# First raw-Bass version of the two-layer pre-norm GNN: per-engine programs, hand-placed semaphores, and dynamic loops over sorted edge groups

A Trainium2 kernel in raw Bass, reviewed for correctness before it was run.

## The reference

~~~python
import numpy as np
import jax
import jax.numpy as jnp
def _softmax(x, axis=-1):
    return jax.nn.softmax(x, axis=axis)
def _gelu(x):
    return jax.nn.gelu(x, approximate=True)
def _silu(x):
    return jax.nn.silu(x)
def _sigmoid(x):
    return jax.nn.sigmoid(x)
def _layernorm(x, axis=-1, eps=1e-05):
    m = jnp.mean(x, axis=axis, keepdims=True)
    v = jnp.var(x, axis=axis, keepdims=True)
    return (x - m) / jnp.sqrt(v + eps)
def _scatter_add(tgt, idx, src, axis=0):
    return tgt.at[idx].add(src)
def _segment_sum(src, seg, n):
    return jax.ops.segment_sum(src, seg, n)
kernel_name = 'mk_gnn_preln_d2_gnn_r8_678772'
def setup_inputs(seed: int=0):
    np.random.seed(seed)
    _w = jnp.asarray
    def _rec_inputs():
        import jax
        import jax.numpy as jnp
        _gk = jax.random.key(seed)
        x = -0.0001006 + 1 * jax.random.normal(jax.random.fold_in(_gk, 1), (6250, 96), jnp.float32)
        src = jax.random.randint(jax.random.fold_in(_gk, 2), (200000,), 0, 6250, jnp.int32)
        dst = jnp.minimum((6250 * jax.random.uniform(jax.random.fold_in(_gk, 3), (200000,)) ** 2.0).astype(jnp.int32), 49999)
        _o = jnp.argsort(dst, stable=True)
        src = src[_o]
        dst = dst[_o]
        edge_attr_17 = jax.random.uniform(jax.random.fold_in(_gk, 11), (200000, 17), jnp.float32, 0.0, 1)
        return (x, src, dst, edge_attr_17)
    x, src, dst, edge_attr_17 = _rec_inputs()
    def _L0_gnn_setup():
        import jax, jax.numpy as jnp
        import numpy as np
        N = 6250
        E = 100000
        D = 96
        ED = 17
        key = jax.random.key(seed)
        ks = jax.random.split(key, 12)
        x = jax.random.normal(ks[0], (N, D), dtype=jnp.float32)
        edge_index = jax.random.randint(ks[1], (2, E), 0, N, dtype=jnp.int64)
        edge_attr = jax.random.uniform(ks[2], (E, ED), dtype=jnp.float32)
        s = 1.0 / np.sqrt(ED)
        W1 = jax.random.uniform(ks[3], (D, ED), jnp.float32, -s, s)
        b1 = jax.random.uniform(ks[4], (D,), jnp.float32, -s, s)
        s = 1.0 / np.sqrt(D)
        W2 = jax.random.uniform(ks[5], (D, D), jnp.float32, -s, s)
        b2 = jax.random.uniform(ks[6], (D,), jnp.float32, -s, s)
        Ws = jax.random.uniform(ks[7], (D, D), jnp.float32, -s, s)
        bs = jax.random.uniform(ks[8], (D,), jnp.float32, -s, s)
        Wn = jax.random.uniform(ks[9], (D, D), jnp.float32, -s, s)
        bn = jax.random.uniform(ks[10], (D,), jnp.float32, -s, s)
        return {'x': x, 'edge_index': edge_index, 'edge_attr': edge_attr, 'W1': W1, 'b1': b1, 'W2': W2, 'b2': b2, 'Ws': Ws, 'bs': bs, 'Wn': Wn, 'bn': bn}
    _L0_gnn_all = _L0_gnn_setup()
    _L0_gnn_in = {k: v for k, v in _L0_gnn_all.items() if k in ('W1', 'b1', 'W2', 'b2', 'Ws', 'bs', 'Wn', 'bn')}
    del _L0_gnn_all
    def _L1_gnn_setup():
        import jax, jax.numpy as jnp
        import numpy as np
        N_NODES = 6250
        N_EDGES = 100000
        D_IN = 96
        D_OUT = 96
        key = jax.random.key(seed)
        k1, k2, k3, k4 = jax.random.split(key, 4)
        x = jax.random.normal(k1, (N_NODES, D_IN), dtype=jnp.float32)
        edge_index = jax.random.randint(k2, (2, N_EDGES), 0, N_NODES, dtype=jnp.int64)
        W = jax.random.normal(k3, (D_IN, D_OUT), dtype=jnp.float32) * (1.0 / np.sqrt(D_IN))
        b = jax.random.normal(k4, (D_OUT,), dtype=jnp.float32) * 0.01
        return {'x': x, 'edge_index': edge_index, 'W': W, 'b': b}
    _L1_gnn_all = _L1_gnn_setup()
    _L1_gnn_in = {k: v for k, v in _L1_gnn_all.items() if k in ('W', 'b')}
    del _L1_gnn_all
    return {'x': x, 'src': src, 'dst': dst, 'edge_attr_17': edge_attr_17, 'L0_gnn_W1': _L0_gnn_in['W1'], 'L0_gnn_b1': _L0_gnn_in['b1'], 'L0_gnn_W2': _L0_gnn_in['W2'], 'L0_gnn_b2': _L0_gnn_in['b2'], 'L0_gnn_Ws': _L0_gnn_in['Ws'], 'L0_gnn_bs': _L0_gnn_in['bs'], 'L0_gnn_Wn': _L0_gnn_in['Wn'], 'L0_gnn_bn': _L0_gnn_in['bn'], 'L1_gnn_W': _L1_gnn_in['W'], 'L1_gnn_b': _L1_gnn_in['b']}
def reference(x, src, dst, edge_attr_17, L0_gnn_W1, L0_gnn_b1, L0_gnn_W2, L0_gnn_b2, L0_gnn_Ws, L0_gnn_bs, L0_gnn_Wn, L0_gnn_bn, L1_gnn_W, L1_gnn_b):
    import jax
    import jax.numpy as jnp
    def _L0_gnn_ref(x, edge_index, edge_attr, W1, b1, W2, b2, Ws, bs, Wn, bn):
        import jax, jax.numpy as jnp
        import numpy as np
        N = 6250
        E = 100000
        D = 96
        ED = 17
        src, dst = (edge_index[0], edge_index[1])
        h = jax.nn.relu(edge_attr @ W1.T + b1)
        w = h @ W2.T + b2
        msg = w * x[src]
        agg = jax.ops.segment_sum(msg, dst, num_segments=x.shape[0])
        return jax.nn.relu(x @ Ws.T + bs + agg @ Wn.T + bn)
    def _L1_gnn_ref(x, edge_index, W, b):
        import jax, jax.numpy as jnp
        import numpy as np
        N_NODES = 6250
        N_EDGES = 100000
        D_IN = 96
        D_OUT = 96
        num_nodes = x.shape[0]
        src, dst = (edge_index[0], edge_index[1])
        messages = x[src] @ W + b
        out = jax.ops.segment_sum(messages, dst, num_segments=num_nodes)
        deg = jax.ops.segment_sum(jnp.ones((dst.shape[0],), dtype=x.dtype), dst, num_segments=num_nodes)
        deg = jnp.clip(deg, 1.0, None)
        return out / deg[:, None]
    edge_index = jnp.stack([src, dst])
    h = jnp.maximum(_layernorm(x, axis=-1), 0.0)
    x = x + _L0_gnn_ref(h, edge_index, edge_attr_17, L0_gnn_W1, L0_gnn_b1, L0_gnn_W2, L0_gnn_b2, L0_gnn_Ws, L0_gnn_bs, L0_gnn_Wn, L0_gnn_bn)
    h = jnp.maximum(_layernorm(x, axis=-1), 0.0)
    x = x + _L1_gnn_ref(h, edge_index, L1_gnn_W, L1_gnn_b)
    return x
_drawn_inputs = setup_inputs
def setup_inputs(seed=0):
    import zlib
    import numpy as np
    out = dict(_drawn_inputs(seed))
    spreads = {}
    factors = {'L1_gnn_b': 8.0}
    for name, (base, spread) in spreads.items():
        noise = np.random.default_rng([zlib.crc32(name.encode()), seed]).standard_normal(out[name].shape)
        drawn = base * np.exp(spread * noise) if base else spread * noise
        out[name] = jnp.asarray(drawn.astype(out[name].dtype))
    for name, factor in factors.items():
        out[name] = (out[name] * factor).astype(out[name].dtype)
    return out
~~~

## The kernel

A first version; none has passed the check yet.

The kernel runs both graph layers on one core. Node features stay in SBUF, normalised rows go to a DRAM table, and rows are gathered per edge in groups of 1024. Because the destinations are sorted, each group touches a short run of 128-node blocks; the kernel computes that run on chip and does the segment sum as one-hot matmuls into PSUM. A ones column carries the biases and the degree. Semaphores with initial credits let loading, gathering, the edge MLP and the aggregation overlap.

~~~python
from contextlib import ExitStack
import concourse.bass as bass
from concourse import mybir
F32 = mybir.dt.float32
I32 = mybir.dt.int32
ALU = mybir.AluOpType
ACT = mybir.ActivationFunctionType
AX = mybir.AxisListType
P = 128
N = 6250
E = 200000
D = 96
DE = 17
D1 = D + 1
TILES = -(-N // P)
LAST = N - (TILES - 1) * P
NPAD = TILES * P
J = 8
GE = J * P
GROUPS = -(-E // GE)
EPAD = GROUPS * GE
STEPS = GROUPS // 2
Q = 7
TURNS = TILES // Q
HALF = 512
BP = 98
EPS = 1e-5
assert GROUPS % 2 == 0 and TILES % Q == 0 and GROUPS % BP == 0
def gnn_program(nc, x, src_ids, dst_ids, dst_flat, edge_attr, w1t, b1, w2t, b2, wst, bs, wnt, bn, w, b, out):
    table = [nc.dram_tensor(f"node_table{n}", (NPAD, D1), F32, kind="Internal").ap() for n in range(2)]
    bounds_dram = nc.dram_tensor("bounds_dram", (GROUPS, 2), I32, kind="Internal").ap()
    with ExitStack() as ctx:
        def sb(name, shape, dt=F32):
            return ctx.enter_context(nc.sbuf_tensor(name, shape, dt))
        def sem(name):
            return ctx.enter_context(nc.semaphore(name))
        x_sb = sb("x_sb", [P, TILES, D])
        xc = sb("xc", [P, TILES, D])
        h_sb = sb("h_sb", [P, TILES, D1])
        acc = sb("acc", [P, TILES, D1])
        stat = sb("stat", [P, 4, TILES])
        dst_i = sb("dst_i", [P, GROUPS * J], I32)
        dst_f = sb("dst_f", [P, GROUPS * J])
        dst_b = sb("dst_b", [BP, GROUPS // BP, GE], I32)
        bnd = sb("bnd", [BP, GROUPS // BP, 2], I32)
        bounds = sb("bounds", [1, GROUPS * 2], I32)
        node_no = sb("node_no", [P, NPAD])
        ident = sb("ident", [P, P])
        idx = [sb(f"idx{s}", [P, J], I32) for s in range(2)]
        gat = [sb(f"gat{s}", [P, J, D1]) for s in range(2)]
        ea = [sb(f"ea{s}", [DE, GE]) for s in range(2)]
        hid = sb("hid", [D1, GE])
        msg = sb("msg", [P, J, D])
        onehot = sb("onehot", [P, J, P])
        stage_h = sb("stage_h", [P, Q, D1])
        stage_a = sb("stage_a", [P, Q, D1])
        ht = sb("ht", [D1, Q, P])
        at = sb("at", [D1, Q, P])
        w1t_sb = sb("w1t_sb", [DE, D])
        b1_sb = sb("b1_sb", [D, 1])
        w2t_sb = sb("w2t_sb", [D1, D])
        wst_sb = sb("wst_sb", [D1, D])
        wnt_sb = sb("wnt_sb", [D1, D])
        w_sb = sb("w_sb", [D1, D])
        hid_ps = ctx.enter_context(nc.psum_tensor("hid_ps", [P, 2 * HALF], F32))
        w_ps = ctx.enter_context(nc.psum_tensor("w_ps", [P, J, P], F32))
        agg_ps = ctx.enter_context(nc.psum_tensor("agg_ps", [P, HALF], F32))
        node_ps = ctx.enter_context(nc.psum_tensor("node_ps", [P, J, P], F32))
        ht_ps = hid_ps[:, :].rearrange("p (q n) -> p q n", n=P)
        at_ps = w_ps
        x_zeroed = sem("x_zeroed")
        x_in = sem("x_in")
        dst_in = sem("dst_in")
        dstb_in = sem("dstb_in")
        weights_in = sem("weights_in")
        bounds_out = sem("bounds_out")
        bounds_in = sem("bounds_in")
        pool_consts = sem("pool_consts")
        bounds_ready = sem("bounds_ready")
        ones_ready = sem("ones_ready")
        dve_done = sem("dve_done")
        var_ready = sem("var_ready")
        std_ready = sem("std_ready")
        h_ready = sem("h_ready")
        table_out = sem("table_out")
        idx_in = [sem(f"idx_in{s}") for s in range(2)]
        ea_in = [sem(f"ea_in{s}") for s in range(2)]
        gat_in = [sem(f"gat_in{s}") for s in range(2)]
        gat_free = [sem(f"gat_free{s}") for s in range(2)]
        hid_done = sem("hid_done")
        relu_done = sem("relu_done")
        w_done = sem("w_done")
        msg_done = sem("msg_done")
        onehot_done = sem("onehot_done")
        agg_done = sem("agg_done")
        acc_added = sem("acc_added")
        layer_done = sem("layer_done")
        stage_done = sem("stage_done")
        trans_done = sem("trans_done")
        copied = sem("copied")
        node_done = sem("node_done")
        node_used = sem("node_used")
        out_ready = sem("out_ready")
        out_written = sem("out_written")
        block = ctx.enter_context(nc.Block())
        def nodes(t):
            return t.rearrange("(t p) d -> p t d", p=P)
        @block.sync
        def _(sp):
            sp.wait_ge(x_zeroed, 1)
            sp.dma_start(x_sb[:, 0:TILES - 1, :], nodes(x[0:(TILES - 1) * P, :])).then_inc(x_in, 16)
            sp.dma_start(x_sb[0:LAST, TILES - 1, :], x[(TILES - 1) * P:N, :]).then_inc(x_in, 16)
            sp.dma_start(dst_b[:, :, :], dst_flat.rearrange("(p q e) -> p q e", p=BP, e=GE)).then_inc(dstb_in, 16)
            sp.dma_start(dst_i[:, :], dst_ids).then_inc(dst_in, 16)
            for tile, array in ((w1t_sb[:, :], w1t), (b1_sb[:, :], b1), (w2t_sb[0:D, :], w2t), (w2t_sb[D:D1, :], b2),
                                (wst_sb[0:D, :], wst), (wst_sb[D:D1, :], bs), (wnt_sb[0:D, :], wnt),
                                (wnt_sb[D:D1, :], bn), (w_sb[0:D, :], w), (w_sb[D:D1, :], b)):
                sp.dma_start(tile, array).then_inc(weights_in, 16)
            sp.wait_ge(bounds_ready, 1)
            sp.dma_start(bounds_dram.rearrange("(p q) c -> p q c", p=BP), bnd[:, :, :]).then_inc(bounds_out, 16)
            sp.wait_ge(bounds_out, 16)
            sp.dma_start(bounds[:, :], bounds_dram.rearrange("g c -> (g c)").rearrange("(a n) -> a n", a=1)).then_inc(bounds_in, 16)
            for layer in range(2):
                sp.wait_ge(h_ready, layer + 1)
                sp.dma_start(nodes(table[layer]), h_sb[:, :, :]).then_inc(table_out, 16)
                with sp.Fori(0, STEPS) as it:
                    for s in range(2):
                        g = it * 2 + s
                        if layer == 0:
                            sp.wait_ge(hid_done, g * 2 + 2)
                            sp.dma_start(ea[s][:, :], edge_attr[bass.ds(g, 1), :, :].rearrange("g c e -> (g c) e")).then_inc(ea_in[s], 16)
                        sp.wait_ge(gat_free[s], it + (layer * STEPS + 1))
                        sp.dma_start(idx[s][:, :], src_ids[bass.ds(g, 1), :, :].rearrange("g p j -> (g p) j")).then_inc(idx_in[s], 16)
            sp.wait_ge(out_ready, 1)
            sp.dma_start(nodes(out[0:(TILES - 1) * P, :]), xc[:, 0:TILES - 1, :]).then_inc(out_written, 16)
            sp.dma_start(out[(TILES - 1) * P:N, :], xc[0:LAST, TILES - 1, :]).then_inc(out_written, 16)
            sp.wait_ge(out_written, 32)
        @block.gpsimd
        def _(pool):
            pool.iota(node_no[:, :], [[1, NPAD]], base=0, channel_multiplier=0,
                      allow_small_or_imprecise_dtypes=True).then_inc(pool_consts, 1)
            pool.memset(ident[:, :], 0.0).then_inc(pool_consts, 1)
            pool.wait_ge(pool_consts, 2)
            pool.affine_select(out=ident[:, :], in_=ident[:, :], compare_op=ALU.not_equal, fill=1.0, base=0,
                               pattern=[[-1, P]], channel_multiplier=1).then_inc(pool_consts, 1)
            for s in range(2):
                pool.sem_inc(gat_free[s], 1)
            for layer in range(2):
                pool.wait_ge(table_out, 16 * (layer + 1))
                with pool.Fori(0, STEPS) as it:
                    for s in range(2):
                        pool.wait_ge(gat_free[s], it + (layer * STEPS + 1))
                        pool.nop(nofuse=True)
                        pool.wait_ge(idx_in[s], it * 16 + (16 * layer * STEPS + 16))
                        pool.nop(nofuse=True)
                        for j in range(J):
                            pool.indirect_dma_start(gat[s][:, j, :], None, table[layer],
                                                    bass.IndirectOffsetOnAxis(ap=idx[s][:, j:j + 1], axis=0)).then_inc(gat_in[s], 16)
        @block.scalar
        def _(act):
            act.sem_inc(relu_done, 2)
            def root(n):
                act.wait_ge(var_ready, n + 1)
                nc.scalar.activation(stat[:, 2, :], stat[:, 1, :], ACT.Sqrt).then_inc(std_ready, 1)
            def to_sbuf(turns_before, both):
                with act.Fori(0, TURNS) as it:
                    act.wait_ge(trans_done, it + (turns_before + 1))
                    act.wait_ge(node_done, it + (turns_before + 1))
                    if both:
                        nc.scalar.activation(ht[:, :, :], ht_ps[0:D1, 0:Q, :], ACT.Copy)
                    nc.scalar.activation(at[:, :, :], at_ps[0:D1, 0:Q, :], ACT.Copy).then_inc(copied, 1)
            root(0)
            act.wait_ge(weights_in, 160)
            act.wait_ge(ones_ready, 1)
            with act.Fori(0, GROUPS) as g:
                for half in range(2):
                    act.wait_ge(hid_done, g * 2 + (half + 5))
                    if half == 0:
                        act.wait_ge(w_done, g + 1)
                    cols = slice(half * HALF, (half + 1) * HALF)
                    nc.scalar.activation(hid[0:D, cols], hid_ps[0:D, cols], ACT.Relu, bias=b1_sb[:, :]).then_inc(relu_done, 1)
            to_sbuf(0, True)
            root(1)
            to_sbuf(TURNS, False)
        @block.tensor
        def _(pe):
            pe.sem_inc(hid_done, 4)
            pe.sem_inc(w_done, 1)
            pe.sem_inc(node_done, 1)
            pe.wait_ge(weights_in, 160)
            pe.wait_ge(pool_consts, 3)
            pe.wait_ge(bounds_in, 16)
            pairs = pe.alloc_register("pe_pairs")
            pe.reg_mov(pairs, 0)
            def aggregate(layer, g, rhs, width):
                first = pe.value_load(bounds[0:1, bass.ds(g * 2, 1)], min_val=0, max_val=TILES - 1)
                end = pe.value_load(bounds[0:1, bass.ds(g * 2 + 1, 1)], min_val=1, max_val=TILES)
                with pe.Fori(first, end) as blk:
                    n = pe.snap(pairs)
                    pe.wait_ge(onehot_done, n + 1)
                    pe.wait_ge(acc_added, n + 1)
                    for j in range(J):
                        last = nc.tensor.matmul(agg_ps[:, 0:width], onehot[:, j, :], rhs[:, j, :], start=(j == 0), stop=(j == J - 1))
                    last.then_inc(agg_done, 1)
                    pe.reg_add(pairs, pairs, 1)
            with pe.Fori(0, STEPS) as it:
                for s in range(2):
                    g = it * 2 + s
                    pe.wait_ge(ea_in[s], it * 16 + 16)
                    for half in range(2):
                        pe.wait_ge(relu_done, g * 2 + (half + 1))
                        cols = slice(half * HALF, (half + 1) * HALF)
                        last = nc.tensor.matmul(hid_ps[0:D, cols], w1t_sb[:, :], ea[s][:, cols], start=True, stop=True)
                        last.then_inc(hid_done, 1)
                    pe.wait_ge(msg_done, g + 1)
                    for half in range(2):
                        pe.wait_ge(relu_done, g * 2 + (half + 3))
                        for j in range(half * J // 2, (half + 1) * J // 2):
                            last = nc.tensor.matmul(w_ps[:, j, 0:D], hid[:, j * P:(j + 1) * P], w2t_sb[:, :], start=True, stop=True)
                    last.then_inc(w_done, 1)
                    pe.wait_ge(msg_done, g + 2)
                    aggregate(0, g, msg, D)
            with pe.Fori(0, TURNS) as it:
                pe.wait_ge(stage_done, it + 1)
                for q in range(Q):
                    nc.tensor.transpose(ht_ps[0:D1, q, :], stage_h[:, q, :], ident[:, :])
                    last = nc.tensor.transpose(at_ps[0:D1, q, :], stage_a[:, q, :], ident[:, :])
                last.then_inc(trans_done, 1)
                pe.wait_ge(copied, it + 1)
                pe.wait_ge(node_used, it + 1)
                for q in range(Q):
                    nc.tensor.matmul(node_ps[:, q, 0:D], ht[:, q, :], wst_sb[:, :], start=True, stop=False)
                    last = nc.tensor.matmul(node_ps[:, q, 0:D], at[0:D, q, :], wnt_sb[0:D, :], start=False, stop=True)
                last.then_inc(node_done, 1)
            with pe.Fori(0, STEPS) as it:
                for s in range(2):
                    g = it * 2 + s
                    pe.wait_ge(gat_in[s], it * (16 * J) + (16 * J * (STEPS + 1)))
                    aggregate(1, g, gat[s], D1)
            with pe.Fori(0, TURNS) as it:
                pe.wait_ge(stage_done, it + (TURNS + 1))
                for q in range(Q):
                    last = nc.tensor.transpose(at_ps[0:D1, q, :], stage_a[:, q, :], ident[:, :])
                last.then_inc(trans_done, 1)
                pe.wait_ge(copied, it + (TURNS + 1))
                pe.wait_ge(node_used, it + (TURNS + 1))
                for q in range(Q):
                    last = nc.tensor.matmul(node_ps[:, q, 0:D], at[:, q, :], w_sb[:, :], start=True, stop=True)
                last.then_inc(node_done, 1)
        @block.vector
        def _(dve):
            steps = [0]
            def step(ins):
                steps[0] += 1
                ins.then_inc(dve_done, 1)
                dve.wait_ge(dve_done, steps[0])
            def bcast(a):
                return a.unsqueeze(2).to_broadcast([P, TILES, D])
            def layernorm(n):
                step(nc.vector.reduce_sum(stat[:, 0, :], x_sb[:, :, :], axis=AX.X))
                step(nc.vector.tensor_single_scalar(stat[:, 0, :], stat[:, 0, :], 1.0 / D, ALU.mult))
                step(nc.vector.tensor_tensor(xc[:, :, :], x_sb[:, :, :], bcast(stat[:, 0, :]), ALU.subtract))
                step(nc.vector.tensor_tensor(h_sb[:, :, 0:D], xc[:, :, :], xc[:, :, :], ALU.mult))
                step(nc.vector.reduce_sum(stat[:, 1, :], h_sb[:, :, 0:D], axis=AX.X))
                nc.vector.tensor_scalar(stat[:, 1, :], stat[:, 1, :], 1.0 / D, EPS, ALU.mult, ALU.add).then_inc(var_ready, 1)
                dve.wait_ge(std_ready, n + 1)
                step(nc.vector.reciprocal(stat[:, 3, :], stat[:, 2, :]))
                nc.vector.scalar_tensor_tensor(h_sb[:, :, 0:D], xc[:, :, :], 0.0, bcast(stat[:, 3, :]), ALU.max, ALU.mult).then_inc(h_ready, 1)
            def aggregate(g, pairs, width):
                first = dve.value_load(bounds[0:1, bass.ds(g * 2, 1)], min_val=0, max_val=TILES - 1)
                end = dve.value_load(bounds[0:1, bass.ds(g * 2 + 1, 1)], min_val=1, max_val=TILES)
                ids = dst_f[:, bass.ds(g * J, J)].unsqueeze(2).to_broadcast([P, J, P])
                with dve.Fori(first, end) as blk:
                    n = dve.snap(pairs)
                    nos = node_no[:, bass.ds(blk * P, P)].unsqueeze(1).to_broadcast([P, J, P])
                    nc.vector.tensor_tensor(onehot[:, :, :], nos, ids, ALU.is_equal).then_inc(onehot_done, 1)
                    dve.wait_ge(acc_added, n + 1)
                    dve.wait_ge(agg_done, n + 1)
                    acc_blk = acc[:, bass.ds(blk, 1), 0:width].rearrange("p a d -> p (a d)")
                    nc.vector.tensor_tensor(acc_blk, acc_blk, agg_ps[:, 0:width], ALU.add).then_inc(acc_added, 1)
                    dve.reg_add(pairs, pairs, 1)
            nc.vector.memset(x_sb[:, TILES - 1, :], 0.0).then_inc(x_zeroed, 1)
            nc.vector.memset(hid[D:D1, :], 1.0).then_inc(ones_ready, 1)
            step(nc.vector.memset(h_sb[:, :, D:D1], 1.0))
            nc.vector.memset(acc[:, :, :], 0.0).then_inc(acc_added, 1)
            dve.wait_ge(dstb_in, 16)
            step(nc.vector.tensor_reduce(bnd[:, :, 0], dst_b[:, :, :], axis=AX.X, op=ALU.min))
            step(nc.vector.tensor_reduce(bnd[:, :, 1], dst_b[:, :, :], axis=AX.X, op=ALU.max))
            step(nc.vector.tensor_single_scalar(bnd[:, :, :], bnd[:, :, :], 7, ALU.logical_shift_right))
            nc.vector.tensor_single_scalar(bnd[:, :, 1], bnd[:, :, 1], 1, ALU.add).then_inc(bounds_ready, 1)
            dve.wait_ge(dst_in, 16)
            step(nc.vector.tensor_copy(dst_f[:, :], dst_i[:, :]))
            dve.wait_ge(x_in, 32)
            layernorm(0)
            dve.wait_ge(weights_in, 160)
            step(nc.vector.tensor_tensor(wst_sb[D:D1, :], wst_sb[D:D1, :], wnt_sb[D:D1, :], ALU.add))
            dve.wait_ge(bounds_in, 16)
            dve.wait_ge(pool_consts, 1)
            pairs = dve.alloc_register("dve_pairs")
            dve.reg_mov(pairs, 0)
            dve.sem_inc(msg_done, 1)
            with dve.Fori(0, STEPS) as it:
                for s in range(2):
                    g = it * 2 + s
                    dve.wait_ge(gat_in[s], it * (16 * J) + 16 * J)
                    dve.wait_ge(w_done, g + 2)
                    nc.vector.tensor_tensor(msg[:, :, :], w_ps[:, :, 0:D], gat[s][:, :, 0:D], ALU.mult).then_inc(msg_done, 1)
                    dve.wait_ge(msg_done, g + 2)
                    dve.sem_inc(gat_free[s], 1)
                    aggregate(g, pairs, D)
            n = dve.snap(pairs)
            dve.wait_ge(acc_added, n + 1)
            dve.sem_inc(node_used, 1)
            with dve.Fori(0, TURNS) as it:
                dve.wait_ge(node_done, it + 1)
                nc.vector.tensor_copy(stage_h[:, :, :], h_sb[:, bass.ds(it * Q, Q), :])
                nc.vector.tensor_copy(stage_a[:, :, :], acc[:, bass.ds(it * Q, Q), :]).then_inc(stage_done, 1)
                dve.wait_ge(node_done, it + 2)
                tiles = x_sb[:, bass.ds(it * Q, Q), :]
                nc.vector.scalar_tensor_tensor(tiles, node_ps[:, 0:Q, 0:D], 0.0, tiles, ALU.max, ALU.add).then_inc(node_used, 1)
            dve.wait_ge(node_used, TURNS + 1)
            step(nc.vector.memset(acc[:, :, :], 0.0))
            layernorm(1)
            with dve.Fori(0, STEPS) as it:
                for s in range(2):
                    g = it * 2 + s
                    aggregate(g, pairs, D1)
                    n = dve.snap(pairs)
                    dve.wait_ge(agg_done, n)
                    dve.sem_inc(gat_free[s], 1)
            n = dve.snap(pairs)
            dve.wait_ge(acc_added, n + 1)
            step(nc.vector.tensor_single_scalar(stat[:, 0, :], acc[:, :, D], 1.0, ALU.max))
            step(nc.vector.reciprocal(stat[:, 1, :], stat[:, 0, :]))
            with dve.Fori(0, TURNS) as it:
                dve.wait_ge(node_done, it + (TURNS + 1))
                nc.vector.tensor_copy(stage_a[:, :, :], acc[:, bass.ds(it * Q, Q), :]).then_inc(stage_done, 1)
                dve.wait_ge(node_done, it + (TURNS + 2))
                o = xc[:, bass.ds(it * Q, Q), :]
                r = stat[:, 1, bass.ds(it * Q, Q)].unsqueeze(2).to_broadcast([P, Q, D])
                nc.vector.tensor_tensor(o, node_ps[:, 0:Q, 0:D], r, ALU.mult).then_inc(node_used, 1)
            dve.wait_ge(node_used, 2 * TURNS + 1)
            nc.vector.tensor_tensor(xc[:, :, :], xc[:, :, :], x_sb[:, :, :], ALU.add).then_inc(out_ready, 1)
def kernel(x, src, dst, edge_attr_17, L0_gnn_W1, L0_gnn_b1, L0_gnn_W2, L0_gnn_b2, L0_gnn_Ws, L0_gnn_bs,
           L0_gnn_Wn, L0_gnn_bn, L1_gnn_W, L1_gnn_b):
    import numpy as np
    import concourse.bacc as bacc
    from concourse.bass_utils import run_bass_kernel_spmd
    def padded(a, fill):
        return np.concatenate([np.asarray(a), np.full((EPAD - E, *a.shape[1:]), fill, np.asarray(a).dtype)])
    src_p = padded(src, 0).reshape(GROUPS, J, P)
    dst_p = padded(dst, NPAD - 1)
    ea_p = padded(edge_attr_17, 0).reshape(GROUPS, GE, DE)
    arrays = {
        "x": x,
        "src_ids": src_p.transpose(0, 2, 1),
        "dst_ids": dst_p.reshape(GROUPS * J, P).T,
        "dst_flat": dst_p,
        "edge_attr": ea_p.transpose(0, 2, 1),
        "w1t": np.asarray(L0_gnn_W1).T, "b1": np.asarray(L0_gnn_b1).reshape(D, 1),
        "w2t": np.asarray(L0_gnn_W2).T, "b2": np.asarray(L0_gnn_b2).reshape(1, D),
        "wst": np.asarray(L0_gnn_Ws).T, "bs": np.asarray(L0_gnn_bs).reshape(1, D),
        "wnt": np.asarray(L0_gnn_Wn).T, "bn": np.asarray(L0_gnn_bn).reshape(1, D),
        "w": L1_gnn_W, "b": np.asarray(L1_gnn_b).reshape(1, D),
    }
    nc = bacc.Bacc("TRN2", target_bir_lowering=False, num_devices=1)
    arrays = {k: np.ascontiguousarray(v) for k, v in arrays.items()}
    aps = [nc.dram_tensor(k, v.shape, mybir.dt.from_np(v.dtype), kind="ExternalInput").ap() for k, v in arrays.items()]
    out = nc.dram_tensor("out", (N, D), F32, kind="ExternalOutput").ap()
    gnn_program(nc, *aps, out)
    return run_bass_kernel_spmd(nc, [arrays], core_ids=[0]).results[0]["out"]
~~~

## The check

The check is the build for the chip, then a run in the instruction-level simulator with its race detector on. The run must end, and the outputs must be finite and agree with the reference within bounds. The ways it can end:

A. it passes
B. a data race: two accesses to the same memory (SBUF, PSUM or DRAM) that nothing orders, a PSUM bank conflict among them
C. a semaphore race: a wait that different increments can meet, or an increment or clear that is not ordered with a wait and can change what the wait sees
D. deadlock or hang: instructions wait on each other for ever, whether the build finds the cycle, the simulator stops, or the run times out
E. NaN or inf turns up in an output or on the way
F. wrong values: finite, but they differ from the reference by more than the check allows
G. a read of memory that was never written or still holds another tile's data, or an access out of bounds
H. the build refuses the kernel: no space, an operand or instruction that the hardware rules do not allow, or a check of the builder such as low-precision accumulation
I. the chip stops the program with an error

## The review, before the run

**Sizes.** TILES=49, LAST=106, GROUPS=196, STEPS=98, TURNS=7. SBUF comes to about 165 KB per partition, under the roughly 208 KiB that the Trainium skill's SBUF page gives as usable. PSUM is 2+2+1+2 = 7 banks, and no matmul output crosses a bank.

**Edge MLP.**
- `hid_done` starts at 4. SP's `wait_ge(hid_done, g * 2 + 2)` for g=2 needs 6, which is both matmuls of g=0, so `ea[0]` is free.
- ACT waits for `g * 2 + (half + 5)`, the matmul of its own half.
- `relu_done` starts at 2. PE needs 2g+half+1 before it overwrites a half of `hid_ps`, and 2g+half+3 before it reads `hid`. Each half is its own bank.
- ACT rewrites `hid` only after `w_done >= g+1`. `w_ps` is guarded by `msg_done >= g+1` on PE and `w_done >= g+2` on DVE.

**Gather slots.**
- `gat_free[s]` gets 1 from Pool and 98 from DVE in layer 0, so layer 1's first wait of 99 is exact.
- Two engines increment it, but DVE's first increment follows a gather that Pool issued after its own.
- Eight gathers share `gat_in[s]`. Every wait is for the full total (128·(it+1), then 128·(99+it)), and the next eight cannot start earlier.
- `idx[s]` is rewritten only after `gat_free`, hence after the gathers that read it. In layer 1 the release follows `agg_done >= n`.

**Aggregation.**
- PE and DVE load the same `bounds` and keep equal `pairs` counters. `acc_added` is pairs+1, through the initial memset.
- PE waits for `acc_added >= n+1` before it reuses `agg_ps`. DVE waits for `agg_done >= n+1` before the add, and so before the next `onehot` or `msg` write.
- The accumulate also waits on its own predecessor, which closes the same-engine read-after-write.
- Every group has min ≤ max, so each inner loop runs at least once. Padding id 6271 gives block 48 and end 49, both inside the `value_load` limits.

**Node phases.**
- `node_done` and `node_used` each start at 1 and reach 8 after layer 0, matching layer 1's first waits. The final wait is 2·7+1 = 15.
- `ht_ps` and `at_ps` alias `hid_ps` and `w_ps`. By then PE has seen `relu_done` 394 and `msg_done` 197, so all readers are finished.
- `start=True`/`start=False` pairs run back to back per `q`. Clearing the bank's bits therefore interrupts no open group, and data already in the bank survives.
- `stage_h` and `ht` carry no increment of their own; they rely on in-order completion before the following `stage_a` or `at` write.

**Same-engine reads on DVE.** `step` orders the statistics and bounds chains. The last write of `h_sb` has no `step`, but `h_ready` → table DMA → gather → `gat_in` orders it before the `stage_h` copy.

**Uninitialised data.** The tail tile of `x_sb` is zeroed before its 106-row DMA. The ones column of `h_sb`, row 96 of `hid` and all of `acc` are memset. `table` is written over all 6272 rows.

**Values.** The layouts of `src_ids`, `dst_ids` and `edge_attr` agree on edge g·1024+j·128+p. `bs+bn` sits in row 96 of `wst_sb`; degree times `b` comes from row 96 of `w_sb`. Node ids are far below 2^24, so fp32 compares and int32 min/max are exact. Matmuls are fp32 throughout. Multiplying by 1/max(deg,1) matches the reference's clipped division.

**Least trusted.** First, `acc[:, bass.ds(blk, 1), 0:width].rearrange("p a d -> p (a d)")`: with width 96, the size-1 dim has step 97 and merges only if the builder ignores size-1 dims. Next is the int32 `tensor_reduce`, if a precision check covers min/max. `dve.wait_ge(pool_consts, 1)` with three Pool increments is harmless: `iota`'s comes first, and Pool waits for 2 before any gather, so `gat_in` orders `node_no` too.

No race, miscount or wrong index was found. What remains is mostly builder acceptance.

A 0.60, B 0.08, C 0.05, D 0.05, E 0.01, F 0.04, G 0.03, H 0.13, I 0.01

Forecast: A

## The result

The version passed the check.

## Why

The run passed, so the builder accepted every operand and the race detector found nothing. The rest is read from the code.

**Gather slots.** Pool gives each `gat_free[s]` one credit, and both SP and Pool wait for `it + (layer * STEPS + 1)`. Trip 1 therefore needs DVE's first release, and layer 1 opens at 99 = 1 + 98. Without the `+ 1`, trip 1 would pass on the credit alone and could refill `gat[s]` and `idx[s]` while they were still in use.

The place of the release matters as well. In layer 0 it follows the `msg` product, because the matmul then reads `msg`. In layer 1 the matmul reads `gat[s]` itself, and there the release comes after `aggregate` and `dve.wait_ge(agg_done, n)`. Layer 0's placement used in layer 1 would let a gather overwrite a matmul operand.

**Edge MLP.** `relu_done` starts at 2. PE writes a half of `hid_ps` at `g * 2 + (half + 1)` but reads `hid` only at `g * 2 + (half + 3)`. With the smaller number on the second wait, group 0 would pass on credits and read `hid` before the ReLU wrote it.

**Aggregation.** PE waits for `acc_added` at n+1 before it restarts `agg_ps`, and DVE waits for `agg_done` at n+1 before the add. PE's wait keeps a new accumulation out of the bank that DVE is reading; its `onehot_done` wait implies the same order if DVE finishes its instructions in order, since DVE issues each `onehot` write after the previous add. Both engines load the same `bounds` and advance `pairs` once per inner trip, across both layers, so the thresholds agree. Each group's minimum is at most its maximum, so the inner loop never runs zero times.

**Padding.** The 704 extra edges (200704 − 200000) go to node 6271, in block 48, whose row is not written to `out`. A fill of 0 would have added them to node 0 and stretched the last group's range over all 49 blocks.

**Biases and degree.** Layer 0 aggregates 96 columns, so column 96 of `acc` stays zero, and `bn` is added into row 96 of `wst_sb`. Layer 1 aggregates 97 columns, so column 96 holds the degree and multiplies `b` in row 96 of `w_sb`. The second layer-0 node matmul has `start=False`; with `start=True` it would discard the `ht` product.

**Same-engine chains.** `step` waits on `dve_done` after the links of the statistics and bounds chains that DVE itself reads next; a link that hands over to another engine or a DMA carries its own semaphore instead. Without that wait, only program order would stand between a statistic's writer and its reader.

**Not settled.** No run leaves a wait out, so the pass does not show which waits are needed. Some repeat another order: PE runs `hid(g)`, `w(g)` and the aggregation in program order, so ACT's `w_done` wait is already implied by its `hid_done` wait, and DVE's `acc_added` wait before the add is implied by `agg_done`, since PE waited for `acc_added` first. The numerical margin is not shown either.

## On a chip

A chip run is not shown. The pairs that share one increment (`stage_h` with `stage_a`, `ht` with `at`) rest on the engine finishing its instructions in order, which the simulator accepted. The Trainium skill's VectorE page warns that the pipeline drain does not make a same-engine read-after-write safe on silicon; the `step` waits cover those chains, but whether timing on the chip exposes anything else was not run.

## The review in hindsight

The forecast was right. What decided it was carrying the initial credits through the loops with real numbers: `gat_free` at 1 + 98 = 99, `node_done` and `node_used` at 8 and 15, `relu_done` at 394 and `msg_done` at 197. Those counts are where a program with hand-placed semaphores would be expected to fail, and each matched its wait.

The largest doubt, 0.13 on the builder, rested on the `p a d -> p (a d)` merge with a size-1 dimension and on the int32 `tensor_reduce`. The pass shows that the builder accepts both.

There are two small gaps. The review calls one wait harmless, but otherwise treats each as if it carried an ordering and does not note that program order already implies several. It also does not work out the largest semaphore value: each `gat_in[s]` reaches 16·8·98·2 = 25088, and nothing shown states a ceiling. Neither changed the outcome.

## What to carry to other kernels

When semaphores start with credits and keep counting across layers, write out the first trip, the first reuse and the first trip of the next phase for each, and check that credits alone cannot meet a consumer's wait. When two phases share a buffer, ask again who reads it last: a release placed correctly after an elementwise product is too early if the next phase feeds the buffer to a matmul. Where several DMAs share one semaphore, wait only for the total of all in flight and check that no further DMA on it can start before those have landed, since the Trainium skill's DMA page says an intermediate value does not tell which bytes have landed.
